# A change to a kernel

A Trainium2 kernel in raw Bass. Each change is traced through the code before it is run; then its result is given, and at the end why.

## The inputs

From the reference program:

~~~python
kernel_name = 'mk_seq_postln_d2_jaxref_r4_61e94e'
~~~

The reference program's inputs, by name, type and shape:

~~~text
L0_attn_hidden_states: float32 [1, 2048, 512]
L0_attn_Wq: float32 [512, 512]
L0_attn_bq: float32 [512]
L0_attn_Wk: float32 [512, 512]
L0_attn_bk: float32 [512]
L0_attn_Wv: float32 [512, 512]
L0_attn_bv: float32 [512]
L0_attn_Wo: float32 [512, 512]
L0_attn_bo: float32 [512]
L0_ffn_router_weight: float32 [64, 512]
L0_ffn_gate_up_proj: float32 [64, 512, 384]
L0_ffn_down_proj: float32 [64, 192, 512]
L1_attn_Wq: float32 [512, 512]
L1_attn_bq: float32 [512]
L1_attn_Wk: float32 [512, 128]
L1_attn_bk: float32 [128]
L1_attn_Wv: float32 [512, 128]
L1_attn_bv: float32 [128]
L1_attn_Wo: float32 [512, 512]
L1_attn_bo: float32 [512]
L1_ffn_weight: float32 [512, 512]
L1_ffn_bias: float32 [512]
L1_ffn_ln_gamma: float32 [512]
L1_ffn_ln_beta: float32 [512]
~~~

## The kernel

This version passes the check below. Parts that the changes do not touch are left out, as marked.

~~~python
from contextlib import ExitStack
import concourse.bass as bass
from concourse import mybir
F32 = mybir.dt.float32
F32R = mybir.dt.float32r
BF16 = mybir.dt.bfloat16
I32 = mybir.dt.int32
U32 = mybir.dt.uint32
ALU = mybir.AluOpType
ACT = mybir.ActivationFunctionType
AX = mybir.AxisListType.X
ds = bass.ds
P = 128
S = 2048
H = 512
HC = H // P
HEADS = 16
D = 32
HALF = D // 2
QC = 512
NQ = S // QC
NT = S // P
KV1 = 4
E = 64
TOPK = 8
CAP = 256
INTER = 192
SLOTS = E * CAP
LN_EPS = 1e-5
Q_EPS = 1e-5
class Count:
    def __init__(self, sem, base=0):
        self.sem, self.base, self.n = sem, base, 0
# ... lines 34 to 39 left out
class Phase:
    def __init__(self, nc, tag, stack):
        self.nc, self.tag, self.stack, self.sems = nc, tag, stack, []
        stack.callback(self.close)
    def sb(self, name, shape, dt=F32):
        return self.stack.enter_context(self.nc.sbuf_tensor(f"{self.tag}_{name}", shape, dt))
    def ps(self, name, shape, dt=F32):
        return self.stack.enter_context(self.nc.psum_tensor(f"{self.tag}_{name}", shape, dt))
    def sem(self, name):
        self.sems.append(self.nc.alloc_semaphore(f"{self.tag}_{name}"))
        return self.sems[-1]
# ... lines 51 to 55 left out
def project_layer0(nc, t, v_sb):
    with ExitStack() as stack:
        ph = Phase(nc, "pa", stack)
# ... lines 59 to 70 left out
        ps_v = [ph.ps(f"ps_v{b}", [P, H]) for b in range(2)]
# ... lines 72 to 81 left out
        PAIRS = 4
        VT = QC // P
        ITERS = NQ // 2
        with nc.Block() as block:
            @block.sync
            def _(sp):
                for p, name in enumerate(("wq0", "wk0", "wv0")):
# ... lines 89 to 93 left out
                with sp.Fori(0, ITERS) as i:
                    for j in range(2):
                        for u in range(PAIRS):
                            p, tile = u // 2, u % 2
                            sp.wait_ge(split_full, i * (2 * PAIRS) + j * PAIRS + u + 1)
                            for part, buf in enumerate((high, low)):
                                dst = t["qk0"][p, part, :, ds(tile * P, P), ds(i * (2 * QC) + j * QC, QC)]
                                sp.dma_start(dst.rearrange("h p n -> p h n"), f32(buf[u % 2][:])).then_inc(stored[u % 2], 16)
                for b in range(2):
                    sp.wait_ge(stored[b], 32 * (PAIRS * NQ // 2 + 1))
            @block.tensor
            def _(pe):
                pe.wait_ge(w_in, 5 * 16)
                with pe.Fori(0, ITERS) as i:
                    for j in range(2):
                        pe.wait_ge(x_in[j], i * 32 + 32)
                        for u in range(PAIRS):
                            p, tile = u // 2, u % 2
                            pe.wait_ge(pair_free, i * (2 * PAIRS) + j * PAIRS + u + 1)
                            for half in range(2):
                                o = (half * 2 + tile) * P
                                for c in range(HC):
                                    mm = pe.matmul(ps_ab[u % 2][:, half, :], w[p][:, c, o:o + P], x[j][:, c, :],
                                                   start=(c == 0), stop=(c == HC - 1))
                            mm.then_inc(pair_full, 1)
                        for k in range(VT):
                            pe.wait_ge(v_free, i * (2 * VT) + j * VT + k + 1)
                            for c in range(HC):
                                mm = pe.matmul(ps_v[k % 2][:], x[j][:, c, k * P:(k + 1) * P], w[2][:, c, :],
                                               start=(c == 0), stop=(c == HC - 1))
                            mm.then_inc(v_full, 1)
# ... lines 125 to 142 left out
            def _(dve):
# ... lines 144 to 146 left out
                with dve.Fori(0, ITERS) as i:
                    step = Count(dve_step, i * (2 * (5 * PAIRS + VT)))
                    for j in range(2):
                        dve.wait_ge(x_in[j], i * 32 + 32)
                        for u in range(PAIRS):
# ... lines 152 to 156 left out
                            step.mark(dve.tensor_tensor(by_cos[:], ab[b][:], cos, ALU.mult))
                            k = step.mark(dve.tensor_tensor(by_sin[:], ab[b][:], sin, ALU.mult))
                            dve.wait_ge(dve_step, k)
                            dve.sem_inc(ab_free, 1)
                            step.mark(dve.tensor_tensor(rot[:, 0, :], by_cos[:, 0, :], by_sin[:, 1, :], ALU.subtract))
                            k = step.mark(dve.tensor_tensor(rot[:, 1, :], by_cos[:, 1, :], by_sin[:, 0, :], ALU.add))
                            dve.wait_ge(dve_step, k)
                            dve.wait_ge(stored[b], i * (4 * 32) + (j * 2 + u // 2) * 32 + 32)
                            k = step.mark(dve.tensor_copy(high[b][:], rot[:]))
                            dve.wait_ge(dve_step, k)
                            dve.tensor_tensor(low[b][:], rot[:], f32(high[b][:]), ALU.subtract).then_inc(split_full, 1)
                            dve.wait_ge(split_full, n)
                        dve.sem_inc(cs_used[j], 1)
                        for k in range(VT):
                            m = i * (2 * VT) + j * VT + k + 1
                            dve.wait_ge(v_full, m)
                            q = step.mark(dve.tensor_tensor(v_sb[:, ds(i * (2 * VT) + j * VT + k, 1), :], ps_v[k % 2][:].unsqueeze(1),
                                                            bv[:].unsqueeze(1), ALU.add))
                            dve.wait_ge(dve_step, q)
                            dve.sem_inc(v_free, 1)
                        dve.sem_inc(x_used[j], 1)
            @block.gpsimd
            def _(pool):
                for b in range(2):
                    pool.sem_inc(x_used[b], 1)
                    pool.sem_inc(cs_used[b], 1)
                with pool.Fori(0, ITERS) as i:
                    for j in range(2):
                        cols = ds(i * (2 * QC) + j * QC, QC)
                        pool.wait_ge(x_used[j], i + 1)
# ... lines 187 to 221 stand in the diff
    scale = D ** -0.5 if layer == 0 else 1.0
    rows = P if layer == 0 else D + 2
    kind = F32R if layer == 0 else BF16
    group = 1 if layer == 0 else HEADS // KV1
    with ExitStack() as stack:
        ph = Phase(nc, f"at{layer}", stack)
        q = [ph.sb(f"q{b}", [rows, S], kind) for b in range(NH)]
        k = [ph.sb(f"k{b}", [rows, S], kind) for b in range(NH)]
        vh = [ph.sb(f"vh{b}", [P, NT, D]) for b in range(NH)]
        shift = [ph.sb(f"shift{b}", [2, S], BF16) if layer == 0 else q[b][D:D + 2, :] for b in range(NH)]
        ones2 = ph.sb("ones2", [2, P], BF16)
        ones = ph.sb("ones", [P, D])
# ... lines 234 to 249 stand in the diff
        const = ph.sem("const")
        kq_in = [ph.sem(f"kq_in{b}") for b in range(NH)]
        shift_in = [ph.sem(f"shift_in{b}") for b in range(NH)]
        vh_ready = ph.sem("vh_ready")
        top_full, top_read = ph.sem("top_full"), ph.sem("top_read")
        top1_ready, topT_full, neg_step, neg_ready = ph.sem("top1_ready"), ph.sem("topT_full"), ph.sem("neg_step"), ph.sem("neg_ready")
        s_full, exp_done = ph.sem("s_full"), ph.sem("exp_done")
        pv_done, pool_done, pool_seen = ph.sem("pv_done"), ph.sem("pool_done"), ph.sem("pool_seen")
# ... lines 258 to 263 stand in the diff
                for j in range(NH):
# ... lines 265 to 273 stand in the diff
            def _(pool):
                n = Count(const)
                n.mark(pool.memset(ones[:], 1.0))
                n.mark(pool.memset(ones2[:], 1.0))
                v = n.mark(pool.memset(ident[:], 0.0))
                pool.wait_ge(const, v)
                v = n.mark(pool.affine_select(out=ident[:], in_=ident[:], compare_op=ALU.not_equal, fill=1.0, base=0,
                                              pattern=[[-1, P]], channel_multiplier=1))
                if plan.causal:
                    pool.wait_ge(const, v)
                    n.mark(pool.tensor_copy(identb[:], ident[:]))
                    n.mark(pool.memset(mask_kq[:], 0.0))
                    v = n.mark(pool.memset(mask_qk[:], 0.0))
                    pool.wait_ge(const, v)
                    n.mark(pool.affine_select(out=mask_kq[:], in_=mask_kq[:], compare_op=ALU.is_ge, fill=-1e30, base=0,
                                              pattern=[[1, P]], channel_multiplier=-1))
                    n.mark(pool.affine_select(out=mask_qk[:], in_=mask_qk[:], compare_op=ALU.is_ge, fill=-1e30, base=0,
                                              pattern=[[-1, P]], channel_multiplier=1))
                n.mark(pool.memset(top1[:], 0.0))
                assert n.n == NCONST
# ... lines 294 to 314 stand in the diff
                        else:
                            pool.tensor_tensor(acc[:, cols], p0[:, cols], p[:, cols], ALU.add).then_inc(pool_done, 2)
                    else:
                        pool.wait_ge(pool_done, NS + h * NS + m)
                        pool.tensor_tensor(acc[:, cols], acc[:, cols], p[:, cols], ALU.add).then_inc(pool_done, 1)
# ... lines 320 to 336 stand in the diff
                    if layer == 0:
                        src = t["qk0"].rearrange("p a s (h r) n -> p a s h r n", r=HALF)
                        for dup in range(2):
                            for part in range(2):
                                sp.dma_start(f32(q[j][dup * 64 + part * D:dup * 64 + part * D + D, :]),
                                             src[0, part, :, ds(h, 1), :, :].rearrange("s h r n -> (s h) r n")).then_inc(kq_in[j], 16)
                        for part in range(2):
                            for dup in range(2):
                                sp.dma_start(f32(k[j][part * 64 + dup * D:part * 64 + dup * D + D, :]),
                                             src[1, part, :, ds(h, 1), :, :].rearrange("s h r n -> (s h) r n")).then_inc(kq_in[j], 16)
                    else:
                        sp.dma_start(q[j][0:D, :], t["q1"].rearrange("s (h r) n -> s h r n", r=HALF)
                                     [:, ds(h, 1), :, :].rearrange("s h r n -> (s h) r n")).then_inc(kq_in[j], 16)
                        sp.dma_start(k[j][0:D, :], t["k1"].rearrange("s (h r) n -> s h r n", r=HALF)
                                     [:, ds(h // group, 1), :, :].rearrange("s h r n -> (s h) r n")).then_inc(kq_in[j], 16)
                def put_shift(h, j):
                    sp.wait_ge(neg_ready, h + 1)
                    for part in range(2):
                        sp.dma_start(shift[j][part:part + 1, :], neg[:, part, :]).then_inc(shift_in[j], 16)
                def put_context(h):
                    sp.wait_ge(ctx_ready, h + 1)
                    dst = t[f"ctx{layer}"].rearrange("(h d) (c n) -> h c d n", d=D, n=QC)
                    sp.dma_start(dst[ds(h, 1), :, :, :].rearrange("h c d n -> (h c) d n"), ctx[:]).then_inc(ctx_out, 16)
                def body(h, j, i):
                    nxt = sp.snap((h + 2) % HEADS)
                    sp.wait_ge(s_full, h * NU + prologue_units)
                    load(nxt, (j + 2) % NH)
                    put_shift(h + 1, after(j, i)[0])
                    put_context(h)
                sp.sem_inc(ctx_out, 16)
                load(0, 0)
                load(1, 1)
                put_shift(0, 0)
                heads(sp, body)
                put_context(HEADS - 1)
                sp.wait_ge(ctx_out, 16 * (HEADS + 1))
                sp.wait_ge(kq_in[(HEADS - 1 + 1) % NH], LOADS * 16 * ((HEADS + NH) // NH))
            @block.tensor
# ... lines 375 to 427 stand in the diff
                        lo = max(plan.first[plan.pool_sums[0]] - qc * QC, 0)
# ... lines 429 to 459 stand in the diff
                pe.wait_ge(kq_in[0], LOADS * 16)
# ... lines 461 to 530 stand in the diff
                if layer == 1:
                    for b in range(NH):
                        dve.memset(k[b][D:D + 2, :], 1.0).then_inc(norm_start, 1)
                    dve.wait_ge(norm_start, 1 + NH)
                tops(0, 0, 0)
                heads(dve, body)
                normalise(HEADS - 1)
def pipeline(eng, stages, tiles):
    lag = len(stages) - 1
    assert (tiles - lag) % 2 == 0
    for step in range(lag):
        for k in range(step + 1):
            stages[k](step - k, (step - k) % 2)
    with eng.Fori(0, (tiles - lag) // 2) as i:
        for j in range(2):
            for k in range(lag + 1):
                stages[k](i * 2 + (lag + j - k), (lag + j - k) % 2)
    for step in range(tiles, tiles + lag):
        for k in range(step - tiles + 1, lag + 1):
            stages[k](step - k, (step - k) % 2)
# ... lines 551 to 554 left out
class Norm:
    OPS = 6
    def __init__(self, ph, name):
        self.stats = ph.sb(f"{name}_stats", [P, 6])
        self.mv = ph.sb(f"{name}_mv", [P, 2])
        self.eps = ph.sb(f"{name}_eps", [P, 1])
        self.var = ph.sb(f"{name}_var", [P, 1])
        self.root = ph.sb(f"{name}_root", [P, 1])
        self.guess = ph.sb(f"{name}_guess", [P, 1])
        self.fix = ph.sb(f"{name}_fix", [P, 1])
        self.rstd = ph.sb(f"{name}_rstd", [P, 1])
        self.seen = ph.sem(f"{name}_seen")
        self.step, self.mv_ready, self.root_ready = ph.sem(f"{name}_step"), ph.sem(f"{name}_mv"), ph.sem(f"{name}_root")
    def prepare(self, dve):
        dve.memset(self.eps[:], LN_EPS).then_inc(self.root_ready, 1)
    def on_vector(self, dve, z, n):
        c = Count(self.step, n * self.OPS)
        dve.wait_ge(self.step, c.mark(dve.bn_stats(self.stats[:], z)))
# ... lines 573 to 577 left out
        dve.wait_ge(self.step, c.mark(dve.reciprocal(self.guess[:], self.root[:])))
        dve.wait_ge(self.step, c.mark(dve.scalar_tensor_tensor(self.fix[:], self.guess[:], self.var[:], self.guess[:], ALU.mult, ALU.mult)))
        dve.wait_ge(self.step, c.mark(dve.tensor_scalar(self.fix[:], self.fix[:], -0.5, 1.5, ALU.mult, ALU.add)))
        dve.wait_ge(self.step, c.mark(dve.tensor_tensor(self.rstd[:], self.guess[:], self.fix[:], ALU.mult)))
# ... lines 582 to 587 left out
def make_identity(pool, ident, sem):
    pool.memset(ident[:], 0.0).then_inc(sem, 1)
    pool.wait_ge(sem, 1)
    pool.affine_select(out=ident[:], in_=ident[:], compare_op=ALU.not_equal, fill=1.0, base=0,
                       pattern=[[-1, P]], channel_multiplier=1).then_inc(sem, 1)
def route(nc, t, w_all, slot_all):
    with ExitStack() as stack:
        ph = Phase(nc, "rt", stack)
# ... lines 596 to 598 left out
        ident = ph.sb("ident", [P, P])
        before = ph.sb("before", [P, P], BF16)
        onesb = ph.sb("onesb", [P, P], BF16)
        expert = ph.sb("expert", [P, E])
        base = ph.sb("base", [P, E])
# ... lines 604 to 613 left out
        index = ph.sb("index", [P, TOPK], U32)
# ... lines 615 to 617 left out
        total = ph.sb("total", [P, 1])
# ... lines 619 to 623 left out
        slot = ph.sb("slot", [P, E])
# ... lines 625 to 629 left out
        ps_o = [ph.ps(f"ps_o{b}", [P, H]) for b in range(2)]
        ps_t = ph.ps("ps_t", [P, HC, P])
        ps_l = ph.ps("ps_l", [P, E])
# ... lines 633 to 645 left out
        with nc.Block() as block:
# ... lines 647 to 664 left out
            def _(pool):
                make_identity(pool, ident, const)
                pool.memset(onesb[:], 1.0).then_inc(const, 1)
                pool.memset(before[:], 1.0).then_inc(const, 1)
# ... lines 669 to 671 left out
                pool.iota(expert[:], pattern=[[1, E]], base=0, channel_multiplier=0, allow_small_or_imprecise_dtypes=True).then_inc(const, 1)
                pool.iota(base[:], pattern=[[CAP, E]], base=0, channel_multiplier=0, allow_small_or_imprecise_dtypes=True).then_inc(const, 1)
                for b in range(2):
                    pool.iota(token[b][:], pattern=[[0, 1]], base=(b - 2) * P, channel_multiplier=1).then_inc(const, 1)
# ... lines 676 to 685 left out
                def scatter(n, b):
                    pool.wait_ge(scat_ready, n + 1)
                    pool.sem_inc(scat_seen, 1)
                    for k in range(TOPK):
                        pool.indirect_dma_start(t["slot_token"], bass.IndirectOffsetOnAxis(ap=scat[b][:, k:k + 1], axis=0),
                                                token[b][:], None, bounds_check=SLOTS - 1, oob_is_err=False).then_inc(scat_dma, 16)
# ... lines 692 to 695 left out
            def _(pe):
# ... lines 697 to 699 left out
                def project(n, b):
                    pe.wait_ge(tile_in[b], visits(n, b) * 32 + 32)
                    pe.wait_ge(o_read, n + 1)
                    for c in range(HC):
                        mm = pe.matmul(ps_o[b][:], ct[b][:, c, :], wo[:, c, :], start=(c == 0), stop=(c == HC - 1))
                    mm.then_inc(o_full, 1)
                def logits(n, b):
                    pe.wait_ge(x1_ready, n + 1)
                    pe.wait_ge(t_read, n + 1)
                    for c in range(HC):
                        mm = pe.transpose(ps_t[:, c, :], x1[b][:, c * P:(c + 1) * P], ident[:])
                    mm.then_inc(t_full, 1)
                    pe.wait_ge(t_read, n + 2)
                    for c in range(HC):
                        mm = pe.matmul(ps_l[:], x1T[:, c, :], wr[:, c, :], start=(c == 0), stop=(c == HC - 1))
                    mm.then_inc(l_full, 1)
# ... lines 716 to 723 left out
            def _(act):
                def turn(n, b):
                    act.wait_ge(t_full, n + 1)
                    act.wait_ge(l_full, n + 1)
                    act.activation(x1T[:], ps_t[:], ACT.Copy).then_inc(t_read, 1)
                    act.wait_ge(nb_ready, n + 1)
                    act.activation(expo[:], best[:], ACT.Exp, bias=nbest[:], accum_out=total[:]).then_inc(e_ready, 1)
# ... lines 731 to 734 left out
            def _(dve):
# ... lines 736 to 738 left out
                def residual(n, b):
# ... lines 740 to 746 left out
                    dve.tensor_scalar(x1[b][:], z[:], norm.mv[:, 0:1], norm.rstd[:], ALU.subtract, ALU.mult).then_inc(x1_ready, 1)
                    dve.wait_ge(x1_ready, n + 1)
                def choose(n, b):
# ... lines 750 to 754 left out
                    dve.tensor_scalar(nbest[:], best[:, 0:1], -1.0, None, ALU.mult).then_inc(nb_ready, 1)
# ... lines 756 to 761 left out
                    dve.wait_ge(r_step, c.mark(dve.reciprocal(rtotal[:], total[:])))
                    dve.wait_ge(r_step, c.mark(dve.tensor_scalar(weight[b][:], expo[:], rtotal[:], None, ALU.mult)))
                    dve.wait_ge(r_step, c.mark(dve.tensor_scalar(rest[:, 0:1], rtotal[:], 1.0, None, ALU.mult)))
                    assert c.n == R_OPS
                def slots(n, b):
# ... lines 767 to 772 left out
                    dve.wait_ge(c_step, c.mark(dve.tensor_tensor(slot[:], slot[:], over[:], ALU.add)))
                    dve.wait_ge(c_step, c.mark(dve.tensor_tensor(hit[:], hit[:], slot[:].unsqueeze(1).to_broadcast([P, TOPK, E]), ALU.mult)))
                    dve.wait_ge(c_step, c.mark(dve.reduce_sum(slot8[:], hit[:], AX)))
# ... lines 776 to 784 left out
def experts(nc, t):
    IA, IB = P, INTER - P
    CT = CAP // P
    with ExitStack() as stack:
        ph = Phase(nc, "ex", stack)
        ident = ph.sb("ident", [P, P])
# ... lines 791 to 795 left out
        at = [ph.sb(f"at{b}", [P, CT], U32) for b in range(2)]
# ... lines 797 to 813 left out
        with nc.Block() as block:
# ... lines 815 to 835 left out
            def _(pool):
                make_identity(pool, ident, const)
                def gather(e, b):
                    pool.wait_ge(at_ready, e + 1)
                    pool.sem_inc(at_seen, 1)
                    for c in range(CT):
                        pool.indirect_dma_start(xe[b][:, c, :], None, t["x1"], bass.IndirectOffsetOnAxis(ap=at[b][:, c:c + 1], axis=0),
                                                bounds_check=S - 1, oob_is_err=False).then_inc(xe_in[b], 16)
                pipeline(pool, [gather, none, none], E)
            @block.tensor
            def _(pe):
# ... lines 847 to 853 left out
                pe.transpose(ps_t[:, 0, 0:P], rows_f[:], ident[:]).then_inc(turned, 1)
                pe.wait_ge(turned, 3)
                def turn(e, b):
                    pe.wait_ge(xe_in[b], visits(e, b) * (16 * CT) + 16 * CT)
                    pe.wait_ge(t_read, e + 1)
                    for c in range(CT):
                        for k in range(HC):
                            mm = pe.transpose(ps_t[:, k, c * P:(c + 1) * P], xe[b][:, c, k * P:(k + 1) * P], ident[:])
                    mm.then_inc(t_full, 1)
                def up(e, b):
# ... lines 864 to 866 left out
                    for n, (lo, hi) in enumerate(((0, IA), (IA, 2 * IA), (2 * IA, 2 * INTER))):
                        for k in range(HC):
                            mm = pe.matmul(ps_g[b][:, n, :], gu[b][:, k, lo:hi], xeT[b][:, k, :], start=(k == 0), stop=(k == HC - 1))
                    mm.then_inc(g_full, 1)
                def down(e, b):
# ... lines 872 to 874 left out
                    for c in range(CT):
                        pe.matmul(ps_y[:, c, :], hid[b][:, 0, c * P:(c + 1) * P], dn[b][:, 0, :], start=True, stop=False)
                        mm = pe.matmul(ps_y[:, c, :], hid[b][P - IB:P, 1, c * P:(c + 1) * P], dn[b][P - IB:P, 1, :], start=False, stop=True)
                    mm.then_inc(y_full, 1)
# ... lines 879 to 881 left out
            def _(act):
# ... lines 883 to 887 left out
                def out(e, b):
                    act.wait_ge(y_full, e + 3)
                    act.wait_ge(y_out[b], visits(e, b) * 16 + 16)
                    for c in range(CT):
                        act.activation(y[b][:, c, :], ps_y[:, c, :], ACT.Copy).then_inc(y_ready, 1)
                pipeline(act, [none, gate, out], E)
            @block.vector
            def _(dve):
# ... lines 896 to 900 left out
                def indices(e, b):
                    dve.wait_ge(t_full, e + 1)
                    dve.tensor_copy(at[b][:], token_of[:, ds(e * CT, CT)]).then_inc(at_ready, 1)
# ... lines 904 to 907 left out
                def product(e, b):
                    dve.wait_ge(silu_ready, 2 * e + 2)
                    dve.wait_ge(y_full, e + 1)
                    dve.tensor_tensor(hid[b][:, 0, :], silu[b][:, 0, :], ps_g[b][:, 1, :], ALU.mult).then_inc(hid_ready, 1)
                    dve.tensor_tensor(hid[b][P - IB:P, 1, :], silu[b][P - IB:P, 1, :], ps_g[b][P - IB:P, 2, :], ALU.mult).then_inc(hid_ready, 1)
# ... lines 913 to 916 left out
                def next_indices(e, b):
                    dve.wait_ge(t_full, e + 3)
                    dve.tensor_copy(at[b][:], token_of[:, ds((e * CT + 2 * CT) % P, CT)]).then_inc(at_ready, 1)
                pipeline(dve, [lambda e, b: (turn(e, b), next_indices(e, b)), product, none], E)
def combine(nc, t, w_all, slot_all, xT_all, v_sb):
    VD = KV1 * D
    with ExitStack() as stack:
        ph = Phase(nc, "cb", stack)
        wv = ph.sb("wv", [P, HC, VD])
        bv = ph.sb("bv", [P, VD])
        ident = ph.sb("ident", [P, P])
        at = [ph.sb(f"at{b}", [P, TOPK], U32) for b in range(2)]
        wt = [ph.sb(f"wt{b}", [P, TOPK]) for b in range(2)]
        part = [ph.sb(f"part{b}", [P, TOPK, H]) for b in range(2)]
# ... lines 931 to 936 left out
        ps_v = ph.ps("ps_v", [P, VD])
# ... lines 938 to 945 left out
        with nc.Block() as block:
# ... lines 947 to 962 left out
            def _(pool):
                make_identity(pool, ident, const)
                def gather(n, b):
                    pool.wait_ge(at_ready, n + 1)
                    pool.sem_inc(at_seen, 1)
                    for k in range(TOPK):
                        pool.indirect_dma_start(part[b][:, k, :], None, t["expert_out"], bass.IndirectOffsetOnAxis(ap=at[b][:, k:k + 1], axis=0),
                                                bounds_check=SLOTS - 1, oob_is_err=False).then_inc(part_in[b], 16)
                pipeline(pool, [gather, none, none], NT)
            @block.vector
            def _(dve):
# ... lines 974 to 992 left out
                def values(n, b):
                    dve.wait_ge(v_full, n + 2)
                    dve.tensor_tensor(v_sb[:, ds(n, 1), :], ps_v[:].unsqueeze(1), bv[:].unsqueeze(1), ALU.add).then_inc(v_read, 1)
# ... lines 996 to 998 left out
            def _(pe):
# ... lines 1000 to 1003 left out
                def turn(n, b):
                    pe.wait_ge(x2_ready, n + 1)
                    pe.wait_ge(t_read, 2 * n + 2)
                    for c in range(HC):
                        mm = pe.transpose(ps_t[:, c, :], x2[b][:, c * P:(c + 1) * P], ident[:])
# ... lines 1009 to 1011 left out
                    for c in range(HC):
                        mm = pe.matmul(ps_v[:], x2T[:, c, :], wv[:, c, :], start=(c == 0), stop=(c == HC - 1))
# ... lines 1014 to 1025 left out
def project_layer1(nc, t, xT_all):
    KR = KV1 * HALF
    with ExitStack() as stack:
        ph = Phase(nc, "pb", stack)
# ... lines 1030 to 1045 left out
        PAIRS = [(wq, 0, 2 * P, P, bq, 0, 2), (wq, P, 3 * P, P, bq, 1, 3), (wk, 0, KR, KR, bk, 0, 1)]
        NP = len(PAIRS)
        ITERS = NQ // 2
        with nc.Block() as block:
            @block.sync
            def _(sp):
# ... lines 1052 to 1058 left out
                with sp.Fori(0, ITERS) as i:
                    for j in range(2):
                        cols = ds(i * (2 * QC) + j * QC, QC)
# ... lines 1062 to 1074 left out
            def _(pe):
                pe.sem_inc(pair_free, 2)
                pe.wait_ge(w_in, 64)
                with pe.Fori(0, ITERS) as i:
                    for j in range(2):
                        for u, (w, first, second, rows, _, _, _) in enumerate(PAIRS):
# ... lines 1081 to 1083 left out
                            for half, o in enumerate((first, second)):
                                for c in range(HC):
                                    mm = pe.matmul(ps_ab[b][0:rows, half, :], w[:, c, o:o + rows], xT_all[:, c, ds(i * (2 * QC) + j * QC, QC)],
# ... lines 1087 to 1105 left out
            def _(dve):
                dve.sem_inc(rot_step, 2)
                with dve.Fori(0, ITERS) as i:
                    step = Count(dve_step, i * (4 * NP))
# ... lines 1110 to 1125 left out
def finish(nc, t, out):
    with ExitStack() as stack:
        ph = Phase(nc, "fi", stack)
# ... lines 1129 to 1132 left out
        ident = ph.sb("ident", [P, P])
# ... lines 1134 to 1157 left out
        with nc.Block() as block:
# ... lines 1159 to 1177 left out
            def _(pool):
# ... lines 1179 to 1182 left out
                def before(n, b):
# ... lines 1184 to 1191 left out
            def _(pe):
# ... lines 1193 to 1198 left out
                def project(n, b):
                    pe.wait_ge(tile_in[b], visits(n, b) * 32 + 32)
                    pe.wait_ge(o_read, n + 1)
                    for c in range(HC):
                        mm = pe.matmul(ps_o[b][:], ct[b][:, c, :], wo[:, c, :], start=(c == 0), stop=(c == HC - 1))
                    mm.then_inc(o_full, 1)
                def ternary(n, b):
                    pe.wait_ge(xn_ready, n + 1)
                    pe.wait_ge(t_read, n + 1)
                    for c in range(HC):
                        mm = pe.transpose(ps_t[:, c, :], xn[b][:, c * P:(c + 1) * P], ident[:])
# ... lines 1210 to 1212 left out
                    for c in range(HC):
                        mm = pe.matmul(ps_f[:], xnT[:, c, :], wt[:, c, :], start=(c == 0), stop=(c == HC - 1))
# ... lines 1215 to 1218 left out
            def _(act):
                for norm in norms:
                    act.wait_ge(norm.root_ready, 1)
                def first(n, b):
# ... lines 1223 to 1230 left out
            def _(dve):
# ... lines 1232 to 1247 left out
                def first(n, b):
# ... lines 1249 to 1275 left out
def build(nc, t, out):
# ... lines 1277 to 1280 left out
    with ExitStack() as top:
# ... lines 1282 to 1286 left out
        with nc.sbuf_tensor("xT_all", [P, HC, S], F32) as xT_all:
# ... lines 1288 to 1291 left out
def head_order(heads, pairs_interleaved):
    import numpy as np
    half, head, r = np.meshgrid(range(2), range(heads), range(HALF), indexing="ij")
# ... lines 1295 to 1365 left out
~~~

## The check

Each version is built for the chip and then run in the instruction-level simulator with its race detector on. The run must end, and the outputs must be finite and agree with the reference within bounds. A version can fail by a data race, a semaphore race, a deadlock, NaN or inf, wrong values, a read of memory that it has not written, or a refusal by the build. The simulator fills memory that was never written with NaN and refuses most reads of bytes that still belong to an earlier tile.

## Change 1, to the kernel above

~~~diff
--- before.py
+++ after.py
@@ -187,35 +187,46 @@
                         pool.wait_ge(cs_used[j], i + 1)
                         pool.dma_start(x[j][:], t["xT"][:, cols].rearrange("(c p) n -> p c n", p=P)).then_inc(x_in[j], 16)
                         pool.dma_start(cs[j][:], t["rope0"][:, :, cols]).then_inc(x_in[j], 16)
+PE_SUMS0, MAX_STEPS0 = (0, 4, 8, 12, 14, 15), 11
+PE_SUMS1, MAX_STEPS1 = (0, 1, 3, 8, 14, 15), 10
 class Plan:
     UNIT = 2 * QC
-    def __init__(self, causal, pe_sums, max_steps):
+    SLOTS = 6
+    def __init__(self, causal, pe_sums, first_step, max_steps):
         self.causal = causal
-        self.first = [kt * P if causal else 0 for kt in range(NT)]
-        self.units = [(kt, half) for kt in range(NT) for half in range(2)
-                      if self.first[kt] < (half + 1) * self.UNIT]
-        self.max_units = [(qt, part) for qt in range(NT) for part in range(2)
-                          if not causal or part * self.UNIT < (qt + 1) * P]
+        self.order = [s // 2 if s % 2 == 0 else NT - 1 - s // 2 for s in range(NT)] if causal else list(range(NT))
+        self.first = [kt * P if causal else 0 for kt in self.order]
+        self.units = [(s, half) for s in range(NT) for half in range(2) if self.first[s] < (half + 1) * self.UNIT]
+        self.max_units = [(qt, part) for qt in range(NT) for part in range(NQ)
+                          if not causal or part * QC < (qt + 1) * P]
         self.pe_sums = pe_sums
-        self.pool_sums = [kt for kt in range(NT) if kt not in pe_sums]
-        per = -(-len(self.max_units) // max_steps)
-        self.max_at = {2 + n: range(n * per, min((n + 1) * per, len(self.max_units))) for n in range(max_steps)}
-        self.max_last = 2 + max_steps
-    def start(self, kt, half):
-        return max(self.first[kt] - half * self.UNIT, 0)
-    def unit(self, kt, half):
-        return self.units.index((kt, half))
-    def chunks(self, kt):
-        return [(qc, max(self.first[kt] - qc * QC, 0)) for qc in range(NQ) if self.first[kt] < (qc + 1) * QC]
+        self.pool_sums = [s for s in range(NT) if s not in pe_sums]
+        places = [(s, slot) for s in range(first_step, first_step + max_steps) for slot in range(self.SLOTS)
+                  if slot >= NQ or self.first[s] < (slot + 1) * QC]
+        total = sum(self.max_keys(*u) for u in self.max_units)
+        self.max_at = {place: [] for place in places}
+        done = 0
+        for n, u in enumerate(self.max_units):
+            self.max_at[places[min(done * len(places) // total, len(places) - 1)]].append(n)
+            done += self.max_keys(*u)
+        self.turn_at = first_step + max_steps
+    def start(self, s, half):
+        return max(self.first[s] - half * self.UNIT, 0)
+    def unit(self, s, half):
+        return self.units.index((s, half))
+    def last_unit(self, s):
+        return max(n for n, (x, _) in enumerate(self.units) if x == s)
+    def chunks(self, s):
+        return [(qc, max(self.first[s] - qc * QC, 0)) for qc in range(NQ) if self.first[s] < (qc + 1) * QC]
     def max_keys(self, qt, part):
         end = (qt + 1) * P if self.causal else S
-        return min(end - part * self.UNIT, self.UNIT)
-    def last_tile(self, qc):
-        return 4 * qc + 3 if self.causal else NT - 1
+        return min(end - part * QC, QC)
+    def last_step(self, qc):
+        return max(s for s in range(NT) if self.first[s] < (qc + 1) * QC)
 def attention(nc, t, layer, v_sb):
-    plan = Plan(False, (0, 3, 6, 9, 12, 15), 11) if layer == 0 else Plan(True, (0, 3, 5, 7, 9, 11, 12, 13, 14, 15), 9)
+    plan = Plan(False, PE_SUMS0, 2, MAX_STEPS0) if layer == 0 else Plan(True, PE_SUMS1, 2, MAX_STEPS1)
     LAG = 2
-    NP = 4
+    NP = 8
     NH = 3
     NU, NM, NS = len(plan.units), len(plan.max_units), len(plan.pool_sums)
     LOADS = 8 if layer == 0 else 2
@@ -234,16 +245,18 @@
         ident = ph.sb("ident", [P, P])
         prob = [ph.sb(f"prob{b}", [P, S]) for b in range(NP)]
         acc = ph.sb("acc", [P, S])
-        top = ph.sb("top", [P, NT, 2])
+        top = ph.sb("top", [P, NT, NQ])
         top1 = ph.sb("top1", [P, NT])
         neg = ph.sb("neg", [NT, 2, P], BF16)
+        den = ph.sb("den", [P, QC])
         rden = ph.sb("rden", [P, QC])
+        raw = ph.sb("raw", [P, QC])
         ctx = ph.sb("ctx", [P, QC])
         if plan.causal:
             identb = ph.sb("identb", [P, P], BF16)
             mask_kq = ph.sb("mask_kq", [P, P], BF16)
             mask_qk = ph.sb("mask_qk", [P, P], BF16)
-        ps_top = ph.ps("ps_top", [P, plan.UNIT])
+        ps_top = [ph.ps(f"ps_top{b}", [P, QC]) for b in range(2)]
         ps_s = [ph.ps(f"ps_s{b}", [P, plan.UNIT]) for b in range(2)]
         ps_v = ph.ps("ps_v", [P, QC])
         ps_d = ph.ps("ps_d", [P, QC])
@@ -258,6 +271,7 @@
         head_full, head_read = ph.sem("head_full"), ph.sem("head_read")
         norm_step, ctx_ready, ctx_out = ph.sem("norm_step"), ph.sem("ctx_ready"), ph.sem("ctx_out")
         norm_start = ph.sem("norm_start")
+        den_ready, raw_ready = ph.sem("den_ready"), ph.sem("raw_ready")
         NCONST = 5 + (5 if plan.causal else 0)
         def heads(eng, body):
             with eng.Fori(0, (HEADS - 1) // NH) as i:
@@ -265,9 +279,7 @@
                     body(i * NH + j, j, i)
         def after(j, i):
             return (j + 1) % NH, i + (j + 1) // NH
-        def last_unit(kt):
-            return max(n for n, (x, _) in enumerate(plan.units) if x == kt)
-        prologue_units = sum(x < LAG for x, _ in plan.units)
+        prologue_units = sum(s < LAG for s, _ in plan.units)
         LAST = (HEADS - 1, 0, (HEADS - 1) // NH)
         with nc.Block() as block:
             @block.gpsimd
@@ -294,21 +306,18 @@
                 def values(h, j):
                     col = pool.snap((h // group) * D) if group > 1 or not isinstance(h, int) else h * D
                     pool.tensor_copy(vh[j][:], v_sb[:, :, ds(col, D)]).then_inc(vh_ready, 1)
-                def step(h, kt):
-                    g = h * NT + kt
-                    if kt not in plan.pool_sums:
+                def step(h, s):
+                    if s not in plan.pool_sums[1:]:
                         return
-                    m = plan.pool_sums.index(kt)
-                    pool.wait_ge(exp_done, h * NU + last_unit(kt) + 1 + 2)
-                    cols = slice(plan.first[kt], S)
-                    p = prob[kt % NP]
-                    if m == 0:
-                        return
+                    m = plan.pool_sums.index(s)
+                    pool.wait_ge(exp_done, h * NU + plan.last_unit(s) + 1 + 2)
+                    cols = slice(plan.first[s], S)
+                    p = prob[s % NP]
                     if m == 1:
                         pool.wait_ge(head_full, h + 1)
                         p0, first = prob[plan.pool_sums[0] % NP], plan.first[plan.pool_sums[0]]
-                        if first < plan.first[kt]:
-                            alone = slice(first, plan.first[kt])
+                        if first < plan.first[s]:
+                            alone = slice(first, plan.first[s])
                             pool.sem_inc(pool_seen, 1)
                             pool.tensor_copy(acc[:, alone], p0[:, alone]).then_inc(pool_done, 1)
                             pool.tensor_tensor(acc[:, cols], p0[:, cols], p[:, cols], ALU.add).then_inc(pool_done, 1)
@@ -320,17 +329,17 @@
                 def body(h, j, i):
                     pool.wait_ge(pv_done, h * NT + NP)
                     values(h + 1, after(j, i)[0])
-                    for kt in range(LAG, NT):
-                        step(h, kt)
-                    for kt in range(LAG):
-                        step(h + 1, kt)
+                    for s in range(LAG, NT):
+                        step(h, s)
+                    for s in range(LAG):
+                        step(h + 1, s)
                 pool.sem_inc(pool_done, NS)
                 values(0, 0)
-                for kt in range(LAG):
-                    step(0, kt)
+                for s in range(LAG):
+                    step(0, s)
                 heads(pool, body)
-                for kt in range(LAG, NT):
-                    step(HEADS - 1, kt)
+                for s in range(LAG, NT):
+                    step(HEADS - 1, s)
             @block.sync
             def _(sp):
                 def load(h, j):
@@ -375,53 +384,65 @@
             def _(pe):
                 def top_unit(h, j, n):
                     qt, part = plan.max_units[n]
-                    keys = plan.max_keys(qt, part)
-                    pe.wait_ge(top_read, h * (NM + 1) + n + 1)
-                    for c in range(-(-keys // QC)):
-                        width = min(keys - c * QC, QC)
-                        base = part * plan.UNIT + c * QC
-                        diagonal = plan.causal and base + width == (qt + 1) * P
-                        kk = P if layer == 0 else D
-                        mm = pe.matmul(ps_top[:, c * QC:c * QC + width], q[j][0:kk, qt * P:(qt + 1) * P],
-                                       k[j][0:kk, base:base + width], start=True, stop=not diagonal)
-                        if diagonal:
-                            mm = pe.matmul(ps_top[:, c * QC + width - P:c * QC + width], identb[:], mask_qk[:], start=False, stop=True)
+                    width = plan.max_keys(qt, part)
+                    base = part * QC
+                    diagonal = plan.causal and base + width == (qt + 1) * P
+                    kk = P if layer == 0 else D
+                    pe.wait_ge(top_read, h * (NM + 1) + max(n, 1))
+                    mm = pe.matmul(ps_top[n % 2][:, 0:width], q[j][0:kk, qt * P:(qt + 1) * P], k[j][0:kk, base:base + width],
+                                   start=True, stop=not diagonal)
+                    if diagonal:
+                        mm = pe.matmul(ps_top[n % 2][:, width - P:width], identb[:], mask_qk[:], start=False, stop=True)
                     mm.then_inc(top_full, 1)
+                def maxima(h, j, s, slot):
+                    if h is None:
+                        return
+                    for n in plan.max_at.get((s, slot), ()):
+                        top_unit(h, j, n)
+                    if (s, slot) == (plan.turn_at, NQ - 1):
+                        top_turn(h)
                 def top_turn(h):
                     pe.wait_ge(top1_ready, h + 1)
-                    pe.transpose(ps_top[0:NT, 0:P], top1[:], ident[:]).then_inc(topT_full, 1)
-                def scores(h, j, i, kt, half):
-                    n = plan.unit(kt, half)
-                    b = n % 2
-                    pe.wait_ge(exp_done, h * NU + n + 1)
-                    if n == 0:
-                        pe.wait_ge(shift_in[j], i * 32 + 32)
-                    for qc, lo in plan.chunks(kt):
-                        if qc // 2 != half:
-                            continue
-                        out = ps_s[b][:, (qc % 2) * QC + lo:(qc % 2 + 1) * QC]
+                    pe.transpose(ps_top[NM % 2][0:NT, 0:P], top1[:], ident[:]).then_inc(topT_full, 1)
+                def scores(h, j, i, s, h1=None, j1=None):
+                    kt = plan.order[s]
+                    for qc, lo in plan.chunks(s):
+                        half = qc // 2
+                        n = plan.unit(s, half)
+                        if lo or qc % 2 == 0:
+                            pe.wait_ge(exp_done, h * NU + n + 1)
+                        if n == 0 and qc == 0:
+                            pe.wait_ge(shift_in[j], i * 32 + 32)
+                        out = ps_s[n % 2][:, (qc % 2) * QC + lo:(qc % 2 + 1) * QC]
                         cols = slice(qc * QC + lo, (qc + 1) * QC)
-                        diagonal = plan.causal and qc * QC + lo == plan.first[kt]
+                        diagonal = plan.causal and qc * QC + lo == plan.first[s]
                         mm = pe.matmul(out, k[j][:, kt * P:(kt + 1) * P], q[j][:, cols], start=True, stop=layer == 1 and not diagonal)
                         if layer == 0:
                             mm = pe.matmul(out, ones2[:], shift[j][:, cols], start=False, stop=True)
                         if diagonal:
-                            mm = pe.matmul(ps_s[b][:, (qc % 2) * QC + lo:(qc % 2) * QC + lo + P], identb[:], mask_kq[:], start=False, stop=True)
-                    mm.then_inc(s_full, 1)
-                def values(h, j, kt):
-                    if kt == 0:
+                            mm = pe.matmul(ps_s[n % 2][:, (qc % 2) * QC + lo:(qc % 2) * QC + lo + P], identb[:], mask_kq[:], start=False, stop=True)
+                        if qc % 2 == 1:
+                            mm.then_inc(s_full, 1)
+                        maxima(h1, j1, s, qc)
+                def values(h, j, s, h1=None, j1=None, at=None):
+                    if s == 0:
                         pe.wait_ge(vh_ready, h + 1)
-                        pe.wait_ge(head_read, h + 1)
-                    pe.wait_ge(exp_done, h * NU + last_unit(kt) + 1 + 2)
-                    p = prob[kt % NP]
-                    for qc, lo in plan.chunks(kt):
-                        mm = pe.matmul(ps_v[qc * D:(qc + 1) * D, lo:QC], vh[j][:, kt, :], p[:, qc * QC + lo:(qc + 1) * QC],
-                                       start=(kt == 0), stop=(kt == plan.last_tile(qc)), skip_group_check=True)
-                    if kt in plan.pe_sums:
-                        for qc, lo in plan.chunks(kt):
+                        pe.wait_ge(head_read, 2 * h + 2)
+                    pe.wait_ge(exp_done, h * NU + plan.last_unit(s) + 1 + 2)
+                    p = prob[s % NP]
+                    for qc, lo in plan.chunks(s):
+                        mm = pe.matmul(ps_v[qc * D:(qc + 1) * D, lo:QC], vh[j][:, plan.order[s], :], p[:, qc * QC + lo:(qc + 1) * QC],
+                                       start=(s == 0), stop=(s == plan.last_step(qc)), skip_group_check=True)
+                    if s in plan.pe_sums:
+                        maxima(h1, j1, at, NQ)
+                        for qc, lo in plan.chunks(s):
                             mm = pe.matmul(ps_d[qc * D:(qc + 1) * D, lo:QC], ones[:], p[:, qc * QC + lo:(qc + 1) * QC],
-                                           start=(kt == 0), stop=False, skip_group_check=True)
-                    mm.then_inc(pv_done, 1)
+                                           start=(s == 0), stop=False, skip_group_check=True)
+                        mm.then_inc(pv_done, 1)
+                    else:
+                        mm.then_inc(pv_done, 1)
+                        maxima(h1, j1, at, NQ)
+                    maxima(h1, j1, at, NQ + 1)
                 def close(h):
                     pe.wait_ge(pool_done, NS + (h + 1) * NS)
                     for qc in range(NQ):
@@ -429,31 +450,19 @@
                         mm = pe.matmul(ps_d[qc * D:(qc + 1) * D, lo:QC], ones[:], acc[:, qc * QC + lo:(qc + 1) * QC],
                                        start=False, stop=True, skip_group_check=True)
                     mm.then_inc(head_full, 1)
-                def step(h, j, i, kt, extra=(), behind=None):
-                    extra = list(extra)
-                    mine = [half for x, half in plan.units if x == kt]
-                    for half in mine:
-                        scores(h, j, i, kt, half)
-                        if extra:
-                            extra.pop(0)()
-                    if behind:
-                        behind()
-                    for f in extra:
-                        f()
                 def body(h, j, i):
                     j1, i1 = after(j, i)
                     pe.wait_ge(kq_in[j1], i1 * (LOADS * 16) + LOADS * 16)
-                    for kt in range(LAG, NT):
-                        tops = [lambda n=n: top_unit(h + 1, j1, n) for n in plan.max_at.get(kt, ())]
-                        if kt == plan.max_last:
-                            tops = [lambda: top_turn(h + 1)]
-                        step(h, j, i, kt, tops, lambda: values(h, j, kt - LAG))
-                    for kt in range(LAG):
-                        step(h + 1, j1, i1, kt, (), lambda: values(h, j, NT - LAG + kt))
+                    for s in range(LAG, NT):
+                        scores(h, j, i, s, h + 1, j1)
+                        values(h, j, s - LAG, h + 1, j1, s)
+                    for s in range(LAG):
+                        scores(h + 1, j1, i1, s)
+                        values(h, j, NT - LAG + s)
                     close(h)
                 pe.sem_inc(top_read, 1)
                 pe.sem_inc(exp_done, 2)
-                pe.sem_inc(head_read, 1)
+                pe.sem_inc(head_read, 2)
                 pe.sem_inc(head_full, 1)
                 pe.sem_inc(pv_done, NP)
                 pe.wait_ge(const, NCONST)
@@ -461,70 +470,82 @@
                 for n in range(NM):
                     top_unit(0, 0, n)
                 top_turn(0)
-                for kt in range(LAG):
-                    step(0, 0, 0, kt)
+                for s in range(LAG):
+                    scores(0, 0, 0, s)
                 heads(pe, body)
                 h, j, i = LAST
-                for kt in range(LAG, NT):
-                    step(h, j, i, kt, (), lambda: values(h, j, kt - LAG))
-                for kt in range(NT - LAG, NT):
-                    values(h, j, kt)
+                for s in range(LAG, NT):
+                    scores(h, j, i, s)
+                    values(h, j, s - LAG)
+                for s in range(NT - LAG, NT):
+                    values(h, j, s)
                 close(h)
             @block.scalar
             def _(act):
-                def step(h, kt):
-                    g = h * NT + kt
-                    act.wait_ge(pv_done, g + 1)
-                    before = kt - NP if kt >= NP else kt - NP + NT
+                def step(h, s):
+                    act.wait_ge(pv_done, h * NT + s + 1)
+                    before = (s - NP) % NT
                     if before in plan.pool_sums:
-                        act.wait_ge(pool_done, h * NS + max(plan.pool_sums.index(before), 1) + 1 + (NS if kt >= NP else 0))
+                        act.wait_ge(pool_done, h * NS + max(plan.pool_sums.index(before), 1) + 1 + (NS if s >= NP else 0))
                     for x, half in plan.units:
-                        if x != kt:
+                        if x != s:
                             continue
-                        n = plan.unit(kt, half)
-                        lo = plan.start(kt, half)
+                        n = plan.unit(s, half)
+                        lo = plan.start(s, half)
                         act.wait_ge(s_full, h * NU + n + 1)
-                        act.activation(prob[kt % NP][:, half * plan.UNIT + lo:(half + 1) * plan.UNIT], ps_s[n % 2][:, lo:],
+                        act.activation(prob[s % NP][:, half * plan.UNIT + lo:(half + 1) * plan.UNIT], ps_s[n % 2][:, lo:],
                                        ACT.Exp, scale=scale).then_inc(exp_done, 1)
+                def denominators(h):
+                    act.wait_ge(head_full, h + 2)
+                    act.wait_ge(norm_step, h + 1)
+                    act.activation(den[:], ps_d[:], ACT.Copy).then_inc(den_ready, 1)
+                    act.wait_ge(den_ready, h + 1)
+                    act.sem_inc(head_read, 1)
                 def body(h, j, i):
-                    for kt in range(LAG, NT):
-                        step(h, kt)
-                    for kt in range(LAG):
-                        step(h + 1, kt)
-                for kt in range(LAG):
-                    step(0, kt)
+                    for s in range(LAG, NT):
+                        step(h, s)
+                    for s in range(LAG):
+                        step(h + 1, s)
+                    denominators(h)
+                for s in range(LAG):
+                    step(0, s)
                 heads(act, body)
-                for kt in range(LAG, NT):
-                    step(HEADS - 1, kt)
+                for s in range(LAG, NT):
+                    step(HEADS - 1, s)
+                denominators(HEADS - 1)
             @block.vector
             def _(dve):
                 def tops(h, j, i):
                     for n, (qt, part) in enumerate(plan.max_units):
                         dve.wait_ge(top_full, h * NM + n + 1)
-                        dve.reduce_max(top[:, qt, part:part + 1], ps_top[:, 0:plan.max_keys(qt, part)], AX).then_inc(top_read, 1)
+                        dve.reduce_max(top[:, qt, part:part + 1], ps_top[n % 2][:, 0:plan.max_keys(qt, part)], AX).then_inc(top_read, 1)
                     dve.wait_ge(top_read, h * (NM + 1) + NM + 1)
                     dve.reduce_max(top1[:], top[:], AX).then_inc(top1_ready, 1)
                     bj, bi = (j - 1) % NH, i - (1 if j == 0 else 0)
                     if not (isinstance(h, int) and h == 0):
                         dve.wait_ge(shift_in[bj], bi * 32 + 32)
                     dve.wait_ge(topT_full, h + 1)
-                    dve.tensor_scalar(neg[:, 0, :], ps_top[0:NT, 0:P], -1.0, None, ALU.mult).then_inc(neg_step, 1)
+                    dve.tensor_scalar(neg[:, 0, :], ps_top[NM % 2][0:NT, 0:P], -1.0, None, ALU.mult).then_inc(neg_step, 1)
                     dve.wait_ge(neg_step, h + 1)
-                    dve.scalar_tensor_tensor(neg[:, 1, :], ps_top[0:NT, 0:P], -1.0, neg[:, 0, :], ALU.mult, ALU.subtract).then_inc(neg_ready, 1)
+                    dve.scalar_tensor_tensor(neg[:, 1, :], ps_top[NM % 2][0:NT, 0:P], -1.0, neg[:, 0, :], ALU.mult, ALU.subtract).then_inc(neg_ready, 1)
                     dve.wait_ge(neg_ready, h + 1)
                     dve.sem_inc(top_read, 1)
                 def normalise(h):
                     dve.wait_ge(head_full, h + 2)
-                    dve.reciprocal(rden[:], ps_d[:]).then_inc(norm_step, 1)
-                    dve.wait_ge(norm_step, h + 1)
+                    dve.tensor_copy(raw[:], ps_v[:]).then_inc(raw_ready, 1)
+                    dve.wait_ge(raw_ready, h + 1)
+                    dve.sem_inc(head_read, 1)
+                    dve.wait_ge(den_ready, h + 1)
+                    dve.reciprocal(rden[:], den[:]).then_inc(norm_step, 1)
+                    dve.wait_ge(norm_step, h + 2)
                     dve.wait_ge(ctx_out, h * 16 + 16)
-                    dve.scalar_tensor_tensor(ctx[:], ps_v[:], 1.0 if layer == 0 else H ** -0.5, rden[:], ALU.mult, ALU.mult).then_inc(ctx_ready, 1)
+                    dve.scalar_tensor_tensor(ctx[:], raw[:], 1.0 if layer == 0 else H ** -0.5, rden[:], ALU.mult, ALU.mult).then_inc(ctx_ready, 1)
                     dve.wait_ge(ctx_ready, h + 1)
-                    dve.sem_inc(head_read, 1)
                 def body(h, j, i):
                     j1, i1 = after(j, i)
                     tops(h + 1, j1, i1)
                     normalise(h)
+                dve.sem_inc(norm_step, 1)
                 dve.wait_ge(const, NCONST)
                 dve.memset(top[:], -3e38).then_inc(norm_start, 1)
                 dve.wait_ge(norm_start, 1)
~~~

### Trace

1. Hunks in the diff's order.
 - Plan: key tiles get a step order `order`, `first` is indexed by step, maxima units are 512 wide, and `max_at` is keyed by (step, slot).
 - Buffers: `NP` goes 4 to 8, `top` becomes [P, 16, 4], `den` and `raw` are new, and `ps_top` becomes two one-bank tensors.
 - Semaphores: `den_ready` and `raw_ready` are new; `last_unit` moves into Plan.
 - Pool: sums are indexed by step.
 - Tensor: `top_unit` alternates banks, `scores` does all chunks of a step with a conditional `exp_done` wait, `values` interleaves maxima, and `head_read` counts by two.
 - Scalar: `denominators` copies `ps_d` to `den`.
 - Vector: `normalise` copies `ps_v` to `raw` and uses `den`; `norm_step` starts at 1.

2. Plan by hand, layer 1. `order` = 0,15,1,14,2,13,3,12,4,11,5,10,6,9,7,8. Units, as (step: numbers):
 - s0: 0,1; s1: 2; s2: 3,4; s3: 5; s4: 6,7; s5: 8.
 - s6: 9,10; s7: 11; s8: 12,13; s9: 14; s10: 15,16.
 - s11: 17; s12: 18,19; s13: 20; s14: 21,22; s15: 23.
 So NU = 24. NM = 4(1+2+3+4) = 40. Layer 0 has NU = 32, NM = 64.

3. Space. Layer 0 visibly holds q 24 KiB, k 24, vh 6, shift 12, prob 64, acc 8, four [P, 512] tensors 8, small ones about 1.5. With `v_sb` at 32 this is about 180 KiB of roughly 208. The allocations in `build` are left out. PSUM is 2 + 4 + 1 + 1 = 8 banks, as before.

4. Do the maxima banks get reused too early? Unit n waits `top_read` at `h * (NM + 1) + max(n, 1)`. The initial count is 1, so after the reads of units 0..n-2 the count is h(NM+1) + 1 + (n-1), which equals the wait. For n = 0 the wait of h(NM+1) + 1 includes the previous head's final `sem_inc` after both `neg` writes. n = 1 uses the other bank and also has that. The transpose into `ps_top[NM % 2]` waits `top1_ready`, which follows all reductions. The banks are protected.

5. Is every maxima unit issued? Slots 0..3 are places only where `first[s] < (slot+1)*QC`, the same test as `chunks`. Slots 4 and 5 are called in `values` in either branch. The turn is at (13, 3) for layer 0 and (12, 3) for layer 1; chunk 3 exists at every step. All units precede it.

6. Probability slots. ACT waits `pv_done` h*16+s+1; with 8 initial, that means the PV of eight steps earlier has ended. For s >= 8 the pool wait is NS + h*NS + idx + 1; for s < 8 it is h*NS + idx + 1, the end of that sum in the previous head. The first pool slot is held until the m = 1 add through `max(..., 1)`. In layer 1 the pool tiles begin at s2 (first 128) and s4 (first 256). `alone` is 128..256, so `acc` is written from 128 on, matching `close`. Step 0 is in both PE sum tuples and covers all columns, so `start=(s == 0)` initialises both accumulators.

7. Head handover. Values of head h wait `head_read` 2h+2: two initial and two per earlier head. Neither reader can run a head ahead, because `head_full` depends on this wait, so the value requires both. ACT writes `den` after `norm_step` h+1, which is the previous reciprocal. DVE reads `den` after `den_ready` h+1. `raw` is rewritten only after the previous `ctx_ready` wait. ACT reaching `denominators(h)` has already issued both first steps of h+1, so the PE can reach `close(h)`. No cycle appears.

8. New operands. ACT and DVE read fp32 PSUM and write fp32 SBUF, which the Trainium skill's PSUM page permits. `ps_v` and `ps_d` are separate banks, so the two readers do not collide.

9. Now the score banks. The removed code waited once per unit: `pe.wait_ge(exp_done, h * NU + n + 1)`. The new one is guarded by `if lo or qc % 2 == 0:`. Does each unit's first chunk satisfy this? In layer 0 every unit starts at an even qc, so yes. In layer 1:
 - kt 1, 2, 3: first chunk has nonzero lo. Waits.
 - kt 5, 6, 7: qc 1, lo 128, 256, 384. Waits.
 - kt 8: qc 2, even. Waits.
 - kt 4, first = 512: chunk 0 fails 512 < 512; chunk 1 has lo = 0 and qc odd. No wait.
 - kt 12, first = 1536: the only chunk is qc 3 with lo = 0. No wait.
 The unit still exists, since 512 < 1024 and 1536 < 2048.

10. Does another wait cover kt 12, which is s = 7, unit 11, buffer `ps_s[1]`? It needs `exp_done` >= 24h + 12, meaning that the exp of unit 9 has ended. The PE instructions before it:
 - `scores(6)`: units 9 and 10 wait 24h+10 and 24h+11.
 - `values(4)`: last unit 7, waits 24h + 10.
 - maxima: wait only on DVE's `top_read`, and DVE's reductions wait only on PE's `top_full`.
 The strongest is 24h+11, which covers the exp of unit 8, not unit 9. Unit 9 is (s6, half 0), kt 3, first 384: ACT reads `ps_s[1][:, 384:1024]`. Unit 11 has the PE write `ps_s[1][:, 512:1024]`, the second bank of the same tensor, with overlapping columns in all quadrants.

11. Could ACT's read be ordered by its own side? ACT waits `s_full` for unit 9, which orders only the write of unit 9 before the read. Nothing makes the later PE write follow that read. Program order on PE says nothing about ACT. The `pv_done`, `pool_done` and `head_read` semaphores add nothing for unit 9 at this place.

12. The same for s = 8, unit 12, `ps_s[0]`: it needs 24h + 13, but `values(5)` waits only 8 + 3 = 24h+11. Unit 10's exp, reading `ps_s[0]` in full, is unordered with the write to `ps_s[0][:, 512:1024]`. Unit 13 (qc 2) then does wait 24h+14, too late for unit 12.

13. Weighing. The skill's PSUM page says a TensorE write beside a ScalarE read in one bank and quadrant is a collision the chip does not arbitrate. Here the access pair is unordered in every head of layer 1, in both steps 7 and 8. Layer 0 has no such unit, and the bank, slot, head and maxima counts close there. Overwritten scores could also give wrong values, but with the race detector on the unordered pair is met first. The forecast is a data race on `ps_s` in layer 1's attention.

Verdict before the run: it fails with a data race (chance of passing: 4 in 100).

### Result

The version failed with a data race.

~~~text
PsumBankConflict: PSUM bank conflict (core 0): PE WRITE(at1_ps_s1) and the earlier Activation READ(at1_ps_s1) both use PSUM bank 5, partitions 0-31, and nothing orders them: the earlier instruction is Activation instruction #946 and engine PE is only synchronized with Activation instructions through #945.
Prior Instruction I-9757 : ACT Activation wait:S[at1_s_full]>=R[Activation_tmp_9754] out=[dt.float32@at1_prob6_set+384:[[2048, 128], [1, 640]]] in=[dt.float32@at1_ps_s1_set+384:[[1024, 128], [1, 640]], 0, 1, 0] func=ActivationFunctionType.Exp  update:S[at1_exp_done]++1
Current Instruction I-8513 :  PE Matmult out=[dt.float32@at1_ps_s1_set+512:[[1024, 128], [1, 512]]] in=[dt.bfloat16@at1_q0_set+1536:[[2048, 34], [1, 512]], dt.bfloat16@at1_k0_set+1536:[[2048, 34], [1, 128]]] start_tensor_calc=True stop_tensor_calc=False tile_size=(64, 128) tile_position=(0, 0) 
~~~

## Trying a fix

Steps 9 to 11 found it: PE I-8513 writes `at1_ps_s1` from 512 while ACT I-9757 reads 640 columns from 384 in bank 5, with PE synchronized only through #945, not #946. The repair must wait at every unit's first chunk, including steps 7 and 8.

~~~diff
--- before.py
+++ after.py
@@ -410,5 +410,5 @@
                         half = qc // 2
                         n = plan.unit(s, half)
-                        if lo or qc % 2 == 0:
+                        if qc % 2 == 0 or plan.first[s] >= qc * QC:
                             pe.wait_ge(exp_done, h * NU + n + 1)
                         if n == 0 and qc == 0:
~~~

An odd chunk now waits exactly when its even neighbour is absent, so units 11 and 12 wait for 24h+12 and 24h+13. Those exps belong to step 6, whose scores are already issued and whose probability slot needs only earlier PE work, so no cycle appears. Layer 0 keeps its waits. Layer 1's later pool sums, maxima and head handover could still hide a second fault, but their counts close. Chance of passing: 88 in 100.

The patched version passed the check.

The run confirms that the wait at each unit's first chunk removes the race and that no second fault shows in the simulator; the patched version was not run on a chip. It cures the fault: only units 11 and 12 gain a wait, and every other chunk waits as before. It gives up no part of the change and adds no more order than those two bank reuses need. One detail of the text before the patch is to be corrected: of the 640 columns that ACT I-9757 reads, the last 512 lie in bank 5, and the first 128 lie in the tensor's other bank.

## Why change 1 failed

The rule in the message is that two engines' accesses to one PSUM bank in the same partition quadrant (here bank 5, partitions 0-31) need an order between them. The Trainium skill's PSUM page says the same per bank and quadrant. Before the change, `scores` ran once per unit and waited on `exp_done` at its top, whatever chunk came first. The change put that wait behind `if lo or qc % 2 == 0:`, which the first chunks of units 11 and 12 do not meet, so the write of unit 11 was not ordered after the exp of unit 9.

By that page, a chip would be harmed if the accesses overlap: `PSUM_COLLISION` and wrong read data. The write could also replace scores before they are read (not run).

The trace in hindsight. The forecast was right. Step 9 found the guard that skips kt 4 and kt 12, and step 10 decided the case by its counts. Recounted and holding are the 24 units, the 24h+10 wait in `values(4)`, and the `ps_top` counts. Step 12's second race, at unit 12, holds by the code but was not shown by a run of its own; the patched version removes it with the same line. The patched version also bears out the closures of steps 4 to 7 in the simulator. Step 3's total rests in part on allocations left out in `build`. Step 9's list omits kt 0, 9 to 11 and 13 to 15, which do wait.

To carry over. When a wait made once per unit is moved into a loop over chunks behind a condition, list every unit's first chunk, including causal tiles starting exactly on an odd 512-column boundary, and check that each still meets that wait, or another that covers it, before its first write.
